# Softmax normalisation moved from the probability rows to the attention output, with transposed reciprocal row sums

A Trainium2 kernel in raw Bass, reviewed for correctness before it was run.

## The reference

~~~python
import numpy as np
import jax
import jax.numpy as jnp
def _softmax(x, axis=-1):
    return jax.nn.softmax(x, axis=axis)
def _gelu(x):
    return jax.nn.gelu(x, approximate=True)
def _silu(x):
    return jax.nn.silu(x)
def _sigmoid(x):
    return jax.nn.sigmoid(x)
def _layernorm(x, axis=-1, eps=1e-05):
    m = jnp.mean(x, axis=axis, keepdims=True)
    v = jnp.var(x, axis=axis, keepdims=True)
    return (x - m) / jnp.sqrt(v + eps)
def _scatter_add(tgt, idx, src, axis=0):
    return tgt.at[idx].add(src)
def _segment_sum(src, seg, n):
    return jax.ops.segment_sum(src, seg, n)
kernel_name = 'mk_seq_preln_d1_jaxref_r8_c625b3'
def setup_inputs(seed: int=0):
    np.random.seed(seed)
    _w = jnp.asarray
    def _L0_attn_setup():
        import jax, jax.numpy as jnp
        import numpy as np
        EMBED = 256
        HEADS = 16
        NOPE = 128
        VDIM = 128
        ROPE = 64
        Q_HEAD = NOPE + ROPE
        KV_RANK = 64
        BASE = 10000.0
        def _rope(x, offset=0):
            d = x.shape[-1]
            n = x.shape[-2]
            theta = BASE ** (-2.0 * jnp.arange(d // 2, dtype=jnp.float32) / d)
            pos = jnp.arange(n, dtype=jnp.float32) + offset
            ang = pos[:, None] * theta[None, :]
            cos, sin = (jnp.cos(ang), jnp.sin(ang))
            x1 = x[..., 0::2]
            x2 = x[..., 1::2]
            o1 = x1 * cos - x2 * sin
            o2 = x1 * sin + x2 * cos
            return jnp.stack([o1, o2], axis=-1).reshape(x.shape)
        key = jax.random.key(seed)
        ks = jax.random.split(key, 6)
        b, n = (2, 256)
        s = lambda fin: 1.0 / np.sqrt(fin)
        return {'x': jax.random.normal(ks[0], (b, n, EMBED), jnp.float32), 'Wqa': jax.random.normal(ks[1], (EMBED, 64), jnp.float32) * s(EMBED), 'Wqb': jax.random.normal(ks[2], (64, HEADS * Q_HEAD), jnp.float32) * s(64), 'Wkva': jax.random.normal(ks[3], (EMBED, KV_RANK + ROPE), jnp.float32) * s(EMBED), 'Wkvb': jax.random.normal(ks[4], (KV_RANK, HEADS * (NOPE + VDIM)), jnp.float32) * s(KV_RANK), 'Wout': jax.random.normal(ks[5], (HEADS * VDIM, EMBED), jnp.float32) * s(HEADS * VDIM)}
    _L0_attn_in = _L0_attn_setup()
    def _L0_ffn_setup():
        import jax, jax.numpy as jnp
        import numpy as np
        TOP_K = 8
        NEG_INF = -1000000000.0
        key = jax.random.key(seed)
        ks = jax.random.split(key, 6)
        B, S, H, I, E, G, GS = (1, 256, 256, 176, 64, 8, 8)
        sc = 0.02
        return {'hidden_states': jax.random.normal(ks[0], (B, S, H), jnp.float32), 'gate_w': jax.random.normal(ks[1], (E, H), jnp.float32) * sc, 'mask_up_w': jax.random.normal(ks[2], (G, H, GS), jnp.float32) * sc, 'gate_proj_w': jax.random.normal(ks[3], (G, I, H), jnp.float32) * sc, 'up_proj_w': jax.random.normal(ks[4], (G, I, H), jnp.float32) * sc, 'down_proj_w': jax.random.normal(ks[5], (G, H, I), jnp.float32) * sc, 'inv_map': jnp.arange(G * GS, dtype=jnp.int64).reshape(G, GS)}
    _L0_ffn_in = _L0_ffn_setup()
    _d = {'L0_attn_x': _L0_attn_in['x'], 'L0_attn_Wqa': _L0_attn_in['Wqa'], 'L0_attn_Wqb': _L0_attn_in['Wqb'], 'L0_attn_Wkva': _L0_attn_in['Wkva'], 'L0_attn_Wkvb': _L0_attn_in['Wkvb'], 'L0_attn_Wout': _L0_attn_in['Wout'], 'L0_ffn_gate_w': _L0_ffn_in['gate_w'], 'L0_ffn_mask_up_w': _L0_ffn_in['mask_up_w'], 'L0_ffn_gate_proj_w': _L0_ffn_in['gate_proj_w'], 'L0_ffn_up_proj_w': _L0_ffn_in['up_proj_w'], 'L0_ffn_down_proj_w': _L0_ffn_in['down_proj_w'], 'L0_ffn_inv_map': _L0_ffn_in['inv_map']}
    _x0 = _d['L0_attn_x']
    _d['L0_attn_x'] = jax.random.normal(jax.random.fold_in(jax.random.key(seed), 1), (4, 1024, 256), dtype=_x0.dtype)
    del _x0
    return _d
def reference(L0_attn_x, L0_attn_Wqa, L0_attn_Wqb, L0_attn_Wkva, L0_attn_Wkvb, L0_attn_Wout, L0_ffn_gate_w, L0_ffn_mask_up_w, L0_ffn_gate_proj_w, L0_ffn_up_proj_w, L0_ffn_down_proj_w, L0_ffn_inv_map):
    def _L0_attn_ref(x, Wqa, Wqb, Wkva, Wkvb, Wout):
        import jax, jax.numpy as jnp
        import numpy as np
        EMBED = 256
        HEADS = 16
        NOPE = 128
        VDIM = 128
        ROPE = 64
        Q_HEAD = NOPE + ROPE
        KV_RANK = 64
        BASE = 10000.0
        def _rope(x, offset=0):
            d = x.shape[-1]
            n = x.shape[-2]
            theta = BASE ** (-2.0 * jnp.arange(d // 2, dtype=jnp.float32) / d)
            pos = jnp.arange(n, dtype=jnp.float32) + offset
            ang = pos[:, None] * theta[None, :]
            cos, sin = (jnp.cos(ang), jnp.sin(ang))
            x1 = x[..., 0::2]
            x2 = x[..., 1::2]
            o1 = x1 * cos - x2 * sin
            o2 = x1 * sin + x2 * cos
            return jnp.stack([o1, o2], axis=-1).reshape(x.shape)
        b, n, _ = x.shape
        q = x @ Wqa @ Wqb
        q = q.reshape(b, n, HEADS, Q_HEAD).transpose(0, 2, 1, 3)
        q_nope, q_pe = (q[..., :NOPE], q[..., NOPE:])
        ckv = x @ Wkva
        compressed, k_pe = (ckv[..., :KV_RANK], ckv[..., KV_RANK:])
        k_pe = jnp.broadcast_to(k_pe[:, None], (b, HEADS, n, ROPE))
        kv = compressed @ Wkvb
        kv = kv.reshape(b, n, HEADS, NOPE + VDIM).transpose(0, 2, 1, 3)
        k_nope, v = (kv[..., :NOPE], kv[..., NOPE:])
        q_pe = _rope(q_pe)
        k_pe = _rope(k_pe)
        qf = jnp.concatenate([q_nope, q_pe], axis=-1)
        kf = jnp.concatenate([k_nope, k_pe], axis=-1)
        scale = 1.0 / np.sqrt(Q_HEAD)
        scores = jnp.einsum('bhnd,bhmd->bhnm', qf, kf) * scale
        causal = jnp.tril(jnp.ones((n, n), dtype=bool))
        scores = jnp.where(causal, scores, jnp.finfo(scores.dtype).min)
        attn = jax.nn.softmax(scores, axis=-1)
        out = jnp.einsum('bhnm,bhmd->bhnd', attn, v)
        out = out.transpose(0, 2, 1, 3).reshape(b, n, HEADS * VDIM)
        return out @ Wout
    def _L0_ffn_ref(hidden_states, gate_w, mask_up_w, gate_proj_w, up_proj_w, down_proj_w, inv_map):
        import jax, jax.numpy as jnp
        import numpy as np
        TOP_K = 8
        NEG_INF = -1000000000.0
        B, S, H = hidden_states.shape
        x = hidden_states.reshape(-1, H)
        N = x.shape[0]
        E = gate_w.shape[0]
        scores = jax.nn.softmax(x @ gate_w.T, axis=-1)
        topk_w, topk_idx = jax.lax.top_k(scores, TOP_K)
        w_e = jnp.zeros((N, E), x.dtype).at[jnp.arange(N)[:, None], topk_idx].add(topk_w)
        flat = w_e[:, inv_map]
        scalar = flat.sum(-1)
        soft = jax.nn.softmax(jnp.where(flat == 0, NEG_INF, flat), axis=-1)
        xg = x[:, None, :] + jnp.einsum('ngi,ghi->ngh', soft, mask_up_w)
        g = jnp.einsum('ngh,gih->ngi', xg, gate_proj_w)
        u = jnp.einsum('ngh,gih->ngi', xg, up_proj_w)
        a = jax.nn.silu(g) * u
        d = jnp.einsum('ngi,ghi->ngh', a, down_proj_w)
        y = jnp.einsum('ng,ngh->nh', scalar, d)
        return y.reshape(B, S, H)
    x = L0_attn_x
    x = x + _L0_attn_ref(_layernorm(x, axis=-1), L0_attn_Wqa, L0_attn_Wqb, L0_attn_Wkva, L0_attn_Wkvb, L0_attn_Wout)
    x = x + _L0_ffn_ref(_layernorm(x, axis=-1), L0_ffn_gate_w, L0_ffn_mask_up_w, L0_ffn_gate_proj_w, L0_ffn_up_proj_w, L0_ffn_down_proj_w, L0_ffn_inv_map)
    return x
_drawn_inputs = setup_inputs
def setup_inputs(seed=0):
    import zlib
    import numpy as np
    out = dict(_drawn_inputs(seed))
    spreads = {}
    factors = {'L0_ffn_gate_w': 8.0,
     'L0_ffn_mask_up_w': 8.0,
     'L0_ffn_gate_proj_w': 8.0,
     'L0_ffn_up_proj_w': 8.0,
     'L0_ffn_down_proj_w': 8.0}
    for name, (base, spread) in spreads.items():
        noise = np.random.default_rng([zlib.crc32(name.encode()), seed]).standard_normal(out[name].shape)
        drawn = base * np.exp(spread * noise) if base else spread * noise
        out[name] = jnp.asarray(drawn.astype(out[name].dtype))
    for name, factor in factors.items():
        out[name] = (out[name] * factor).astype(out[name].dtype)
    return out
~~~

## The kernel before

This version passed the check below.

Parts that the change does not touch are left out, as marked.

~~~python
import numpy as np
import concourse.bass as bass
from concourse import mybir
from contextlib import ExitStack
F32 = mybir.dt.float32
F32R = mybir.dt.float32r
BF16 = mybir.dt.bfloat16
I32 = mybir.dt.int32
ALU = mybir.AluOpType
ACT = mybir.ActivationFunctionType
AX = mybir.AxisListType
B, N, D = 4, 1024, 256
H, NOPE, VD, ROPE = 16, 128, 128, 64
QH = NOPE + ROPE
RANK = 64
P = 128
KC = D // P
NT = N // P
PAIRS = H // 2
SCALE = 1.0 / np.sqrt(QH)
EPS = 1e-5
NEG = -3.0e38
G, GS, I, E, TOPK = 8, 8, 176, 64, 8
GI = G * I
MC = GI // P
GU = 2 * I
QC = 512
NC2 = N // QC
PW = [[(4 * c + j + 1) * P for j in range(4)] for c in range(NC2)]
POFF = [[sum(PW[c][:j]) for j in range(4)] for c in range(NC2)]
PBUF = sum(PW[1])
UNITS = [(0, 0), (1, 0), (0, 1), (1, 1)]
S_BATCH = 4 + 16 * PAIRS
Q_BATCH = 4 + 4 * PAIRS
TU = [4, 4, 8, 8]
T_PAIR = sum(TU)
def mm(nc, out, lhsT, rhs, start, stop):
    return nc.tensor.matmul(out, lhsT, rhs, start=start, stop=stop, skip_group_check=True)
class Spots:
    def __init__(self, tensor):
        self.tensor, self.n = tensor, 0
    def next(self):
# ... lines 43 to 47 left out
def attention_weights(nc, t, ins):
    with ExitStack() as ctx:
        def sb(name, shape, dt=F32):
            return ctx.enter_context(nc.sbuf_tensor(name, shape, dt))
        def sem(name):
            return ctx.enter_context(nc.semaphore(name))
# ... lines 54 to 61 left out
        ps = ctx.enter_context(nc.psum_tensor("wps", [P, 8, 512], F32))
# ... lines 63 to 76 left out
        def _(sp):
# ... lines 78 to 82 left out
            sp.dma_start(wout[:], ins["Wout"].rearrange("(h p) n -> p h n", p=P)).then_inc(loaded, 16)
            sp.dma_start(t.ident[:], ins["ident"]).then_inc(loaded, 16)
            sp.dma_start(mask[:], ins["mask"]).then_inc(loaded, 16)
            sp.dma_start(t.cosT[:], ins["cos"]).then_inc(loaded, 16)
# ... lines 87 to 92 left out
        LOADS = 11
# ... lines 94 to 112 left out
        def _(act):
            act.wait_ge(loaded, 16 * LOADS)
            for k in (0, 1):
# ... lines 116 to 122 left out
                nc.scalar.copy(t.wqa[:, 0, :, 64 * k:64 * k + 64], wqa[:])
            nc.scalar.copy(t.wk[:, 0, :, 64:128], wkva[:, :, 0:RANK]).then_inc(plain_h, 1)
            for h in range(H):
                act.wait_ge(heads_T, h + 1)
                nc.scalar.copy(wT[:, h, :], ps[:, h % 8, 0:3 * P]).then_inc(heads_T_sb, 1)
            for h in range(H):
                r = 64 * (h % 2)
                act.wait_ge(prod, h + 1)
                nc.scalar.mul(wq[:, h // 2, 0, h % 2, 64:128], ps[:, h % 8, 0:RANK], SCALE)
                nc.scalar.copy(t.w2h[r:r + 64, h // 2, :], ps[r:r + 64, h % 8, RANK:RANK + D]).then_inc(prod_h, 1)
        @block.vector
        def _(dve):
# ... lines 135 to 153 left out
            for h in range(H):
# ... lines 155 to 157 left out
                nc.vector.scalar_tensor_tensor(out=wq[:, h // 2, 1, h % 2, 64:128], in0=ps[:, h % 8, 0:RANK],
                                               scalar=float(SCALE), in1=cols.bitcast(F32),
                                               op0=ALU.mult, op1=ALU.subtract)
                nc.vector.tensor_tensor(t.w2l[r:r + 64, h // 2, :], ps[r:r + 64, h % 8, RANK:RANK + D],
                                        t.w2h[r:r + 64, h // 2, :].bitcast(F32), ALU.subtract).then_inc(prod_done, 1)
def attention(nc, t, ins):
    with ExitStack() as ctx:
        def sb(name, shape, dt=F32):
            return ctx.enter_context(nc.sbuf_tensor(name, shape, dt))
        def sem(name):
            return ctx.enter_context(nc.semaphore(name))
        xb = sb("xb", [P, NT, D])
        kTh, kTl = sb("kTh", [P, N], F32R), sb("kTl", [P, N], F32R)
        vh, vl = sb("vh", [P, NT, 192], F32R), sb("vl", [P, NT, 192], F32R)
        xq = sb("xq", [P, N], F32R)
        wqs = sb("wqs", [P, 2, 2, 192], F32R)
        qh, ql = sb("qh", [P, 2, N], F32R), sb("ql", [P, 2, N], F32R)
        psb = sb("psb", [P, 2, PBUF])
        pTh, pTl = sb("pTh", [P, 3, QC], F32R), sb("pTl", [P, 3, QC], F32R)
        osb = sb("osb", [P, PAIRS, N])
        rot1, rot2 = sb("rot1", [P, 2, QC]), sb("rot2", [64, 2, QC])
        nmax, lsum, linv = sb("nmax", [P, 2, 4]), sb("lsum", [P, 2, 4]), sb("linv", [P, 2, 4])
        stats, aggr = sb("stats", [P, NT, 6]), sb("aggr", [P, NT, 2])
        vareps, std, rstd = sb("vareps", [P, NT]), sb("std", [P, NT]), sb("rstd", [P, NT])
        spot_v = Spots(sb("spot_v", [1, 64]))
        xn = psb[:, 0, 0:NT * D].rearrange("p (t d) -> p t d", t=NT)
        banks = ctx.enter_context(nc.psum_tensor("aps", [P, 8, 512], F32))
        sps = banks[:, 0:4, :].rearrange("p (s b) n -> p s b n", s=2)
        tps = banks[:, 4:7, :]
        ops = banks[:, 7, :]
        x_loaded, x_stored = sem("x_loaded"), sem("x_stored")
        zeroed = sem("v_zeroed")
        st1, st2, st3, st4, st5 = (sem("stats_done"), sem("aggr_done"), sem("vareps_done"), sem("std_done"),
                                   sem("rstd_done"))
        xn_ready = sem("xn_ready")
        xT_ps, xT_h, xT_l = sem("xT_ps"), sem("xT_h"), sem("xT_l")
        xq_ps, xq_h, xq_rdy = sem("xq_ps"), sem("xq_h"), sem("xq_ready")
        k_ps, k_rot, k_add, k_high, k_rdy = (sem("k_ps"), sem("k_rotated"), sem("k_added"), sem("k_high"),
                                             sem("k_ready"))
        v_ps, v_h, v_rdy = sem("v_ps"), sem("v_h"), sem("v_ready")
        wq_loaded = sem("wq_loaded")
        q_ps, q_rot, q_add, q_high, q_split = (sem("q_ps"), sem("q_rotated"), sem("q_added"), sem("q_high"),
                                               sem("q_split"))
        s_ready, m_ready, e_done, l_inv, p_norm = (sem("scores_ready"), sem("max_ready"), sem("exp_done"),
                                                   sem("rowsum_inverted"), sem("p_normalised"))
        t_ready, t_high, t_low, pv_done = sem("pT_ready"), sem("pT_high"), sem("pT_low"), sem("pv_done")
        o_sb = sem("o_in_sbuf")
        oh_rdy, ol_rdy, y_used, y_ready, x2_ready = (sem("o_high"), sem("o_low"), sem("o_projected"),
                                                     sem("y_ready"), sem("x2_ready"))
        block = ctx.enter_context(nc.Block())
        x_v = ins["x"].rearrange("b (t p) d -> b p t d", p=P)
        x2_v = t.x2_dram.rearrange("b (t p) d -> b p t d", p=P)
        def s_(v, j):
            return ("s", v, j)
        PROLOGUE = [("q", q, 0) for q in range(4)] + [s_(0, j) for j in range(4)]
        BODY = [[s_(1, j) for j in range(4)],
                [s_(2, j) for j in range(4)],
                [s_(3, 0), ("q", 4, 0), s_(3, 1), ("q", 5, 0), s_(3, 2), ("q", 6, 0), s_(3, 3)],
                [s_(4, 0), s_(4, 1), ("q", 7, 0), s_(4, 2), s_(4, 3)]]
        FLAT = [x for g in BODY for x in g]
        assert len(FLAT) % 2 == 0 and len(PROLOGUE) % 2 == 0 and T_PAIR % 3 == 0
        SLOT = {x: n % 2 for n, x in enumerate(PROLOGUE)}
        BEFORE = {x: PROLOGUE[n - 2] if n >= 2 else None for n, x in enumerate(PROLOGUE)}
        BSLOT = {x: n % 2 for n, x in enumerate(FLAT)}
        BBEFORE = {}
        for n, x in enumerate(FLAT):
            if n >= 2:
                BBEFORE[x] = FLAT[n - 2]
            else:
                k, v, j = FLAT[n - 2]
                BBEFORE[x] = (k, v - 4, j)
        def s_index(v, j):
            return 4 * v + j
        def plan(g):
            first = sum(TU[:g])
            n = TU[g]
            ts = [("t", first + k) for k in range(n)]
            xs = [("x", x) for x in BODY[g]]
# ... lines 236 to 242 left out
        PLAN = [plan(g) for g in range(4)]
# ... lines 244 to 250 left out
        def _(sp):
            with sp.Fori(0, B) as b:
                sp.wait_ge(x_stored, b * 16 + 1)
                sp.dma_start(xb[:], x_v[bass.ds(b, 1)].rearrange("a p t d -> (a p) t d")).then_inc(x_loaded, 16)
                sp.dma_start(wqs[:].bitcast(F32), t.wq_dram[0]).then_inc(wq_loaded, 16)
                with sp.Fori(0, PAIRS) as r:
# ... lines 257 to 260 left out
                sp.wait_ge(x2_ready, b * NT + NT)
                sp.dma_start(x2_v[bass.ds(b, 1)].rearrange("a p t d -> (a p) t d"), xb[:]).then_inc(x_stored, 16)
            sp.wait_ge(x_stored, 16 * B + 1)
        @block.tensor
        def _(pe):
            with pe.Fori(0, B) as b:
# ... lines 267 to 286 left out
                for g in range(2):
# ... lines 288 to 294 left out
                    last.then_inc(v_ps, 1)
                def q_job(slot, q, base):
                    a, c = UNITS[q % 4]
                    if q % 4 == 0:
                        pe.wait_ge(wq_loaded, (b * (PAIRS + 1) + (base[0] if base else 0) + q // 4 + 1) * 16)
                    rhs = xq[:, c * QC:(c + 1) * QC]
                    for wp in range(2):
                        mm(nc, sps[:, slot, 0, :], wqs[:, wp, a, 0:P], rhs, wp == 0, wp == 1)
                    for wp in range(2):
                        last = mm(nc, sps[0:64, slot, 1, :], wqs[:, wp, a, P:192], rhs, wp == 0, wp == 1)
                    last.then_inc(q_ps, 1)
                def s_job(slot, v, j, qbase):
                    a, c = UNITS[v % 4]
                    if j == 0:
                        pe.wait_ge(q_split, qbase + v + 1)
                    w = PW[c][j]
                    tok = slice((4 * c + j) * P, (4 * c + j + 1) * P)
                    segs = [(s, min(QC, w - s)) for s in range(0, w, QC)]
                    for n, (q, ks) in enumerate(((qh, (kTh, kTl)), (ql, (kTh,)))):
                        for i, (s, m) in enumerate(segs):
                            for kk, kt in enumerate(ks):
                                diag = s + m == w
                                last = mm(nc, sps[:, slot, i, 0:m], q[:, a, tok], kt[:, s:s + m],
                                          n == 0 and kk == 0, n == 1 and not diag)
                    i = len(segs) - 1
                    m = segs[i][1]
                    mm(nc, sps[:, slot, i, m - P:m], t.ident_b[:], t.mask_b[:], False, True).then_inc(s_ready, 1)
                def slot_free(before, sbase, qbase):
                    if before is None:
                        return
                    kind, v, j = before
                    if kind == "s":
                        pe.wait_ge(e_done, sbase + s_index(v, j) + 1)
                    else:
                        pe.wait_ge(q_rot, qbase + v + 1)
                sb0, qb0 = b * S_BATCH, b * Q_BATCH
                pe.wait_ge(xq_rdy, b * 2 + 2)
                pe.wait_ge(k_rdy, b * 2 + 2)
                pe.wait_ge(v_rdy, b * 2 + 2)
                for x in PROLOGUE:
                    slot_free(BEFORE[x], sb0, qb0)
                    if x[0] == "q":
                        q_job(SLOT[x], x[1], None)
                    else:
                        s_job(SLOT[x], x[1], x[2], qb0)
                with pe.Fori(0, PAIRS) as r:
                    sbase = pe.snap(b * S_BATCH + r * 16)
                    qbase = pe.snap(b * Q_BATCH + r * 4)
                    tbase = pe.snap(b * (PAIRS * T_PAIR) + r * T_PAIR)
                    obase = pe.snap(b * (PAIRS * 2) + r * 2)
                    def t_job(n):
                        u, kb = t_unit(n)
                        if kb == 0:
                            pe.wait_ge(p_norm, sbase + 4 * u + 4)
                        pe.wait_ge(t_low, tbase + n + 1)
                        for j in range(t_cols(n) // P, 4):
                            off = POFF[UNITS[u][1]][j] + kb * P
                            last = nc.tensor.transpose(tps[:, n % 3, j * P:(j + 1) * P],
                                                       psb[:, u % 2, off:off + P], t.ident[:])
                        last.then_inc(t_ready, 1)
                    def pv_job(n):
                        u, kb = t_unit(n)
                        a, c = UNITS[u]
                        if a == 0 and kb == 0:
                            pe.wait_ge(o_sb, obase + c + 1)
                        pe.wait_ge(t_low, tbase + n + 4)
                        s = t_cols(n)
                        cols = slice(64, 192) if a == 0 else slice(0, P)
                        for i, (v, pt) in enumerate(((vh, pTh), (vl, pTh), (vh, pTl))):
                            last = mm(nc, ops[:, s:QC], v[:, kb, cols], pt[:, n % 3, s:QC],
                                      a == 0 and kb == 0 and i == 0, a == 1 and kb == TU[u] - 1 and i == 2)
                        last.then_inc(pv_done, 1)
                    pending = []
                    for g in range(4):
                        for what, x in PLAN[g]:
                            if what == "x":
                                slot_free(BBEFORE[x], sbase, qbase)
                                if x[0] == "q":
                                    q_job(BSLOT[x], x[1], (r,))
                                else:
                                    s_job(BSLOT[x], x[1], x[2], qbase)
                            else:
                                t_job(x)
                                pending.append(x)
                                if len(pending) > 2:
                                    pv_job(pending.pop(0))
                    for n in pending:
                        pv_job(n)
                pe.wait_ge(e_done, b * S_BATCH + S_BATCH)
                pe.wait_ge(p_norm, b * S_BATCH + S_BATCH)
                pe.wait_ge(o_sb, b * (PAIRS * 2) + PAIRS * 2 + 1)
                for pr in range(PAIRS):
                    pe.wait_ge(ol_rdy, b * PAIRS + pr + 1)
                    for i in range(NT):
                        tok = slice(i * P, (i + 1) * P)
                        for n, (o, w) in enumerate(((qh, t.w2h), (qh, t.w2l), (ql, t.w2h))):
                            last = mm(nc, banks[:, i, 0:D], o[:, pr % 2, tok], w[:, pr, :],
                                      pr == 0 and n == 0, pr == PAIRS - 1 and n == 2)
                        if pr == PAIRS - 1:
                            last.then_inc(y_ready, 1)
# ... lines 395 to 397 left out
        def _(act):
            with act.Fori(0, B) as b:
                act.wait_ge(st3, b + 1)
                nc.scalar.activation(std[:], vareps[:], ACT.Sqrt).then_inc(st4, 1)
                for n in range(4):
                    k, g = n // 2, n % 2
                    act.wait_ge(xT_ps, b * 4 + n + 1)
                    nc.scalar.copy(qh[:, k, g * QC:(g + 1) * QC], banks[:, n, :]).then_inc(xT_h, 1)
                for c in range(NC2):
                    act.wait_ge(xq_ps, b * 2 + c + 1)
                    nc.scalar.copy(xq[:, c * QC:(c + 1) * QC], banks[:, 4 + c, :]).then_inc(xq_h, 1)
                for g in range(2):
                    act.wait_ge(v_ps, b * 2 + g + 1)
# ... lines 411 to 414 left out
                for c in range(NC2):
                    cols = slice(c * QC, (c + 1) * QC)
                    act.wait_ge(k_add, b * 2 + c + 1)
                    nc.scalar.copy(kTh[:, cols], rot1[:, c, :]).then_inc(k_high, 1)
                def q_high_job(q, qbase):
                    a, c = UNITS[q % 4]
                    act.wait_ge(q_add, qbase + q + 1)
                    nc.scalar.copy(qh[:, a, c * QC:(c + 1) * QC], rot1[:, q % 2, :]).then_inc(q_high, 1)
                def exp_job(v, j, sbase):
                    c = UNITS[v % 4][1]
                    off, w = POFF[c][j], PW[c][j]
                    act.wait_ge(m_ready, sbase + s_index(v, j) + 1)
                    slot = BSLOT[s_(v, j)] if v else SLOT[s_(v, j)]
                    nc.scalar.activation(psb[:, v % 2, off:off + w],
                                         sps[:, slot, :, :].rearrange("p b n -> p (b n)")[:, 0:w], ACT.Exp,
                                         bias=nmax[:, v % 2, j:j + 1], scale=1.0,
                                         accum_out=lsum[:, v % 2, j:j + 1]).then_inc(e_done, 1)
                sb0 = b * S_BATCH
                for q in range(4):
                    q_high_job(q, b * Q_BATCH)
                for j in range(4):
                    exp_job(0, j, sb0)
                with act.Fori(0, PAIRS) as r:
                    sbase = act.snap(b * S_BATCH + r * 16)
                    qbase = act.snap(b * Q_BATCH + r * 4)
                    tbase = act.snap(b * (PAIRS * T_PAIR) + r * T_PAIR)
                    obase = act.snap(b * (PAIRS * 2) + r * 2)
                    def high_job(n):
                        s = t_cols(n)
                        act.wait_ge(t_ready, tbase + n + 1)
                        act.wait_ge(pv_done, tbase + n + 1)
                        nc.scalar.copy(pTh[:, n % 3, s:QC], tps[:, n % 3, s:QC]).then_inc(t_high, 1)
                    def o_job(c):
                        act.wait_ge(pv_done, tbase + sum(TU[:2 * c + 2]) + 3)
                        nc.scalar.copy(osb[:, bass.ds(r, 1), c * QC:(c + 1) * QC].rearrange("p a n -> p (a n)"),
                                       ops).then_inc(o_sb, 1)
                    for g in range(4):
                        due = []
                        for what, x in PLAN[g]:
                            for d in due:
                                d[1] -= 1
                            if due and due[0][1] < 0:
                                q_high_job(due.pop(0)[0], qbase)
                            if what == "x" and x[0] == "q":
                                due.append([x[1], 2])
                            if what == "t":
                                high_job(x)
                                if x == sum(TU[:2]) + 2:
                                    o_job(0)
                            elif x[0] == "s":
                                exp_job(x[1], x[2], sbase)
                        for d in due:
                            q_high_job(d[0], qbase)
                    o_job(1)
                act.wait_ge(q_split, b * Q_BATCH + Q_BATCH)
                for pr in range(PAIRS):
                    if pr >= 2:
                        act.wait_ge(y_used, b * (PAIRS - 1) + pr - 1)
                    nc.scalar.copy(qh[:, pr % 2, :], osb[:, pr, :]).then_inc(oh_rdy, 1)
        @block.vector
        def _(dve):
            nc.vector.memset(spot_v.tensor[:], 0.0).then_inc(x_stored, 1)
            nc.vector.memset(vh[:].bitcast(F32), 0.0).then_inc(zeroed, 1)
            nc.vector.memset(vl[:].bitcast(F32), 0.0).then_inc(zeroed, 1)
            nc.vector.memset(nmax[:], 0.0).then_inc(t_low, 3)
            nc.vector.memset(lsum[:], 0.0).then_inc(pv_done, 3)
            nc.vector.memset(linv[:], 0.0).then_inc(o_sb, 1)
            with dve.Fori(0, B) as b:
                dve.wait_ge(x_loaded, b * 16 + 16)
                for i in range(NT):
                    nc.vector.bn_stats(stats[:, i, :], xb[:, i, :]).then_inc(st1, 1)
                vector_waits(nc, spot_v, st1, b * NT + NT)
                for i in range(NT):
                    nc.vector.bn_aggr(aggr[:, i, :], stats[:, i, :]).then_inc(st2, 1)
                dve.wait_ge(st2, b * NT + NT)
                nc.vector.tensor_scalar(vareps[:], aggr[:, :, 1], EPS, None, ALU.add).then_inc(st3, 1)
                dve.wait_ge(st4, b + 1)
                nc.vector.reciprocal(rstd[:], std[:]).then_inc(st5, 1)
                dve.wait_ge(st5, b + 1)
                for i in range(NT):
                    nc.vector.tensor_scalar(xn[:, i, :], xb[:, i, :], aggr[:, i, 0:1], rstd[:, i:i + 1],
                                            ALU.subtract, ALU.mult).then_inc(xn_ready, 1)
                for n in range(4):
                    k, g = n // 2, n % 2
                    dve.wait_ge(xT_h, b * 4 + n + 1)
                    cols = slice(g * QC, (g + 1) * QC)
                    nc.vector.tensor_tensor(ql[:, k, cols], banks[:, n, :], qh[:, k, cols].bitcast(F32),
                                            ALU.subtract).then_inc(xT_l, 1)
# ... lines 503 to 507 left out
                for c in range(NC2):
                    cols = slice(c * QC, (c + 1) * QC)
                    kb = (6, 0)[c]
                    dve.wait_ge(k_ps, b * 2 + c + 1)
                    nc.vector.tensor_tensor(rot1[:, c, :], banks[:, kb, :], t.cosT[:, cols], ALU.mult)
                    nc.vector.tensor_tensor(rot2[:, c, :], banks[0:64, kb + 1, :], t.sinT[:, cols],
                                            ALU.mult).then_inc(k_rot, 1)
                for g in range(2):
                    dve.wait_ge(v_h, b * 2 + g + 1)
                    nc.vector.tensor_tensor(vl[:, 4 * g:4 * g + 4, 64:128],
                                            banks[:, 2 + g, 0:256].rearrange("p (t c) -> p t c", t=4),
                                            vh[:, 4 * g:4 * g + 4, 64:128].bitcast(F32), ALU.subtract).then_inc(v_rdy, 1)
                def max_job(v, j, sbase):
                    c = UNITS[v % 4][1]
                    dve.wait_ge(s_ready, sbase + s_index(v, j) + 1)
                    slot = BSLOT[s_(v, j)] if v else SLOT[s_(v, j)]
                    nc.vector.tensor_reduce(out=nmax[:, v % 2, j:j + 1],
                                            in_=sps[:, slot, :, :].rearrange("p b n -> p (b n)")[:, 0:PW[c][j]],
                                            axis=AX.X, op=ALU.max, negate=True).then_inc(m_ready, 1)
                def norm_job(v, j, sbase):
                    dve.wait_ge(e_done, sbase + s_index(v, j) + 1)
                    nc.vector.reciprocal(linv[:, v % 2, j:j + 1], lsum[:, v % 2, j:j + 1]).then_inc(l_inv, 1)
                    c = UNITS[v % 4][1]
                    row = psb[:, v % 2, POFF[c][j]:POFF[c][j] + PW[c][j]]
                    dve.wait_ge(l_inv, sbase + s_index(v, j) + 1)
                    nc.vector.tensor_scalar(row, row, linv[:, v % 2, j:j + 1], None, ALU.mult).then_inc(p_norm, 1)
                def rot_job(slot, q, qbase):
                    c = UNITS[q % 4][1]
                    cols = slice(c * QC, (c + 1) * QC)
                    dve.wait_ge(q_ps, qbase + q + 1)
                    if q >= 2:
                        dve.wait_ge(q_split, qbase + q - 1)
                    nc.vector.tensor_tensor(rot1[:, q % 2, :], sps[:, slot, 0, :], t.cosT[:, cols], ALU.mult)
                    nc.vector.tensor_tensor(rot2[:, q % 2, :], sps[0:64, slot, 1, :], t.sinT[:, cols],
                                            ALU.mult).then_inc(q_rot, 1)
                dve.wait_ge(k_rdy, b * 2 + 2)
                sb0, qb0 = b * S_BATCH, b * Q_BATCH
                for x in PROLOGUE:
                    if x[0] == "q":
                        rot_job(SLOT[x], x[1], qb0)
                    else:
                        max_job(x[1], x[2], sb0)
                for j in range(4):
                    norm_job(0, j, sb0)
                with dve.Fori(0, PAIRS) as r:
                    sbase = dve.snap(b * S_BATCH + r * 16)
                    qbase = dve.snap(b * Q_BATCH + r * 4)
                    tbase = dve.snap(b * (PAIRS * T_PAIR) + r * T_PAIR)
                    def low_job(n):
                        s = t_cols(n)
                        dve.wait_ge(t_high, tbase + n + 1)
                        nc.vector.tensor_tensor(pTl[:, n % 3, s:QC], tps[:, n % 3, s:QC],
                                                pTh[:, n % 3, s:QC].bitcast(F32), ALU.subtract).then_inc(t_low, 1)
                    for g in range(4):
                        due = []
                        for what, x in PLAN[g]:
                            if what == "t":
                                low_job(x)
                                if due:
                                    norm_job(*due.pop(0), sbase)
                            elif x[0] == "q":
                                rot_job(BSLOT[x], x[1], qbase)
                            else:
                                max_job(x[1], x[2], sbase)
                                due.append((x[1], x[2]))
                        for x in due:
                            norm_job(*x, sbase)
                for pr in range(PAIRS):
                    dve.wait_ge(oh_rdy, b * PAIRS + pr + 1)
                    nc.vector.tensor_tensor(ql[:, pr % 2, :], osb[:, pr, :], qh[:, pr % 2, :].bitcast(F32),
                                            ALU.subtract).then_inc(ol_rdy, 1)
                for i in range(NT):
                    dve.wait_ge(y_ready, b * NT + i + 1)
                    nc.vector.tensor_tensor(xb[:, i, :], banks[:, i, 0:D], xb[:, i, :], ALU.add).then_inc(x2_ready, 1)
        @block.gpsimd
        def _(pool):
            def split(buf, oh, ol, added, high, done, n):
                nc.gpsimd.tensor_tensor(rot1[0:64, buf, :], rot1[0:64, buf, :], rot2[:, buf, :], ALU.add)\
                    .then_inc(added, 1)
                pool.wait_ge(high, n + 1)
                nc.gpsimd.tensor_tensor(ol, rot1[:, buf, :], oh.bitcast(F32), ALU.subtract).then_inc(done, 1)
            with pool.Fori(0, B) as b:
                for c in range(NC2):
                    pool.wait_ge(k_rot, b * 2 + c + 1)
                    cols = slice(c * QC, (c + 1) * QC)
                    split(c, kTh[:, cols], kTl[:, cols], k_add, k_high, k_rdy, b * 2 + c)
                def split_job(q, qbase):
                    a, c = UNITS[q % 4]
                    cols = slice(c * QC, (c + 1) * QC)
                    pool.wait_ge(q_rot, qbase + q + 1)
                    split(q % 2, qh[:, a, cols], ql[:, a, cols], q_add, q_high, q_split, qbase + q)
                for q in range(4):
                    split_job(q, b * Q_BATCH)
                with pool.Fori(0, PAIRS) as r:
                    qbase = pool.snap(b * Q_BATCH + r * 4)
                    for q in range(4, 8):
                        split_job(q, qbase)
def ffn(nc, t, ins, out):
    NG = B
    with ExitStack() as ctx:
        def sb(name, shape, dt=F32):
            return ctx.enter_context(nc.sbuf_tensor(name, shape, dt))
        def sem(name):
            return ctx.enter_context(nc.semaphore(name))
        raw = sb("f_raw", [P, 3, MC * D])
        wth, wtl = sb("wth", [P, KC, 2 * GI], F32R), sb("wtl", [P, KC, 2 * GI], F32R)
        dh, dl = sb("dh", [P, MC, D], F32R), sb("dl", [P, MC, D], F32R)
# ... lines 615 to 641 left out
        banks = ctx.enter_context(nc.psum_tensor("fps", [P, 8, 512], F32))
# ... lines 643 to 655 left out
        LOADS = 4 + G + 4 + G
# ... lines 657 to 660 left out
        WJOBS = [("w", w, k, m, min(4, MC - m)) for w in range(2) for k in range(KC) for m in range(0, MC, 4)]
# ... lines 662 to 675 left out
        def _(sp):
# ... lines 677 to 688 left out
            with sp.Fori(0, NG) as b:
                sp.wait_ge(x_stored, b * (16 * NT) + 1)
                sp.dma_start(x2[:], x2_v[bass.ds(b, 1)].rearrange("a p t d -> (a p) t d")).then_inc(x_loaded, 16)
                for i in range(NT):
                    sp.wait_ge(o_ready, b * NT + i + 1)
# ... lines 694 to 696 left out
        N_LOADED = 16 * (2 + 2 * G + 4)
# ... lines 698 to 807 left out
        def _(act):
            for j, job in enumerate(WJOBS):
                act.wait_ge(w_ps, j + 1)
                nc.scalar.copy(w_dest(job, True), w_bank(j)).then_inc(w_h, 1)
            for q in range(2):
                act.wait_ge(mw_ps, q + 1)
                if q >= 1:
                    act.wait_ge(mw_rdy, q)
                nc.scalar.copy(mwh[:], banks[:, 6 + q, 0:GU]).then_inc(mw_h, 1)
            with act.Fori(0, NG) as b:
                act.wait_ge(st3, b + 1)
                nc.scalar.activation(std[:], vareps[:], ACT.Sqrt).then_inc(st4, 1)
                for n in range(4):
                    k, g = n // 2, n % 2
                    act.wait_ge(xT_ps, b * 4 + n + 1)
                    nc.scalar.copy(xTh[:, k, g * QC:(g + 1) * QC], banks[:, n, :]).then_inc(xT_h, 1)
                act.wait_ge(lg_sub, b + 1)
                nc.scalar.activation(sc, lg, ACT.Exp).then_inc(lg_exp, 1)
                act.wait_ge(wT_ps, b + 1)
                nc.scalar.copy(wselT[:].rearrange("p a n -> p (a n)"), banks[:, 5, :]).then_inc(wT_sb, 1)
                act.wait_ge(fl_sub, b + 1)
                nc.scalar.activation(sc, lg, ACT.Exp).then_inc(fl_exp, 1)
                for n in range(4):
                    q, hh = n // 2, n % 2
                    act.wait_ge(sT_ps, b * 4 + n + 1)
                    nc.scalar.copy(sT[:, q, hh * QC:(hh + 1) * QC], banks[:, (7, 0, 1, 2)[n], :]).then_inc(sT_rdy, 1)
                def high(i):
                    for q in range(3):
# ... lines 836 to 850 left out
        def _(dve):
            dve.wait_ge(loaded, N_LOADED)
            for c in range(4):
                nc.vector.tensor_copy(mu4[:, :, :, c * GS:(c + 1) * GS], mu_raw[:]).then_inc(mu_rdy, 1)
            nc.vector.memset(spot_v.tensor[:], 0.0).then_inc(x_stored, 1)
            nc.vector.memset(mw[:].bitcast(F32), 0.0)
            nc.vector.tensor_copy(inv_f[:], inv_raw[:].rearrange("p (e w) -> p e w", w=words)[:, :, 0]).then_inc(chain, 1)
            dve.wait_ge(chain, 1)
            nc.vector.tensor_scalar(inv_n[:], inv_f[:], 0.0, float(E), ALU.is_lt, ALU.mult).then_inc(chain, 1)
            dve.wait_ge(chain, 2)
            nc.vector.tensor_tensor(inv_f[:], inv_f[:], inv_n[:], ALU.add).then_inc(chain, 1)
# ... lines 862 to 868 left out
            for q in range(2):
                dve.wait_ge(mw_h, q + 1)
                nc.vector.tensor_tensor(mwl[:], banks[:, 6 + q, 0:GU], mwh[:].bitcast(F32), ALU.subtract).then_inc(chain, 1)
                dve.wait_ge(chain, 4 + 2 * q)
                nc.vector.tensor_scalar(mwl[:], mwl[:], hl_mask[:, 1:2], None, ALU.mult).then_inc(chain, 1)
                dve.wait_ge(chain, 5 + 2 * q)
                for gg in range(4):
# ... lines 876 to 881 left out
            with dve.Fori(0, NG) as b:
# ... lines 883 to 896 left out
                dve.wait_ge(st2, b * NT + NT)
                nc.vector.tensor_scalar(vareps[:], aggr[:, :, 1], EPS, None, ALU.add).then_inc(st3, 1)
                dve.wait_ge(st4, b + 1)
                step(nc.vector.reciprocal(rstd[:], std[:]))
                for i in range(NT):
                    nc.vector.tensor_scalar(xn[:, i, :], x2[:, i, :], aggr[:, i, 0:1], rstd[:, i:i + 1],
                                            ALU.subtract, ALU.mult).then_inc(xn_ready, 1)
                for n in range(4):
                    k, g = n // 2, n % 2
# ... lines 906 to 943 left out
                nc.vector.tensor_copy(sst.rearrange("p m (r h s) -> p m r h s", r=2, h=2)[:, :, :, 0, :],
                                      soft_h[:].bitcast(F32).unsqueeze(2).to_broadcast([P, NT * G, 2, GS])).then_inc(soft_rdy, 1)
                for r in range(2):
                    nc.vector.tensor_tensor(sst[:, :, (2 * r + 1) * GS:(2 * r + 2) * GS], scf, soft_h[:].bitcast(F32),
# ... lines 948 to 972 left out
def build(nc, ins, out):
    with ExitStack() as ctx:
        t = Shared()
        t.wq_dram = nc.dram_tensor("wq_scratch", [PAIRS + 1, P, 2, 2, 192], F32, kind="Internal").ap()
        t.x2_dram = nc.dram_tensor("x2_scratch", [B, N, D], F32, kind="Internal").ap()
        t.ident = ctx.enter_context(nc.sbuf_tensor("ident", [P, P], F32))
        with ExitStack() as at:
            def sb(name, shape, dt=F32):
                return at.enter_context(nc.sbuf_tensor(name, shape, dt))
# ... lines 982 to 1003 left out
def kernel(L0_attn_x, L0_attn_Wqa, L0_attn_Wqb, L0_attn_Wkva, L0_attn_Wkvb, L0_attn_Wout, L0_ffn_gate_w,
# ... lines 1005 to 1015 left out
    for k, v in arrays.items():
        ins[k] = nc.dram_tensor(f"in_{k}", v.shape, mybir.dt.from_np(v.dtype), kind="ExternalInput").ap()
        feed[f"in_{k}"] = v
    out = nc.dram_tensor("out", (B, N, D), F32, kind="ExternalOutput").ap()
# ... lines 1020 to 1023 left out
~~~

## The change

The Vector engine used to multiply every exponentiated score row by its reciprocal row sum before the transposes. This version leaves the probabilities unnormalised and scales the much smaller output as it leaves PSUM. GpSimd spreads each head's reciprocals over 64 columns, the tensor engine transposes them into a free score slot, and ScalarE copies them to `linv_b`. The Vector engine then forms `ops * linv_b` into `osb`, and transposes may start as soon as a unit's exponentials exist.

~~~diff
--- before.py
+++ after.py
@@ -176,8 +176,10 @@
         pTh, pTl = sb("pTh", [P, 3, QC], F32R), sb("pTl", [P, 3, QC], F32R)
         osb = sb("osb", [P, PAIRS, N])
         rot1, rot2 = sb("rot1", [P, 2, QC]), sb("rot2", [64, 2, QC])
         nmax, lsum, linv = sb("nmax", [P, 2, 4]), sb("lsum", [P, 2, 4]), sb("linv", [P, 2, 4])
+        lrep, ones = sb("lrep", [P, 4, P]), sb("ones", [P, 4])
+        linv_b = sb("linv_b", [P, 2, QC])
         stats, aggr = sb("stats", [P, NT, 6]), sb("aggr", [P, NT, 2])
         vareps, std, rstd = sb("vareps", [P, NT]), sb("std", [P, NT]), sb("rstd", [P, NT])
         spot_v = Spots(sb("spot_v", [1, 64]))
         xn = psb[:, 0, 0:NT * D].rearrange("p (t d) -> p t d", t=NT)
@@ -197,10 +199,11 @@
         v_ps, v_h, v_rdy = sem("v_ps"), sem("v_h"), sem("v_ready")
         wq_loaded = sem("wq_loaded")
         q_ps, q_rot, q_add, q_high, q_split = (sem("q_ps"), sem("q_rotated"), sem("q_added"), sem("q_high"),
                                                sem("q_split"))
-        s_ready, m_ready, e_done, l_inv, p_norm = (sem("scores_ready"), sem("max_ready"), sem("exp_done"),
-                                                   sem("rowsum_inverted"), sem("p_normalised"))
+        s_ready, m_ready, e_done = sem("scores_ready"), sem("max_ready"), sem("exp_done")
+        l_inv, l_rep, l_ps, l_sb = (sem("rowsums_inverted"), sem("inverses_repeated"), sem("inverses_ps"),
+                                    sem("inverses_sb"))
         t_ready, t_high, t_low, pv_done = sem("pT_ready"), sem("pT_high"), sem("pT_low"), sem("pv_done")
         o_sb = sem("o_in_sbuf")
         oh_rdy, ol_rdy, y_used, y_ready, x2_ready = (sem("o_high"), sem("o_low"), sem("o_projected"),
                                                      sem("y_ready"), sem("x2_ready"))
@@ -210,11 +213,11 @@
         def s_(v, j):
             return ("s", v, j)
         PROLOGUE = [("q", q, 0) for q in range(4)] + [s_(0, j) for j in range(4)]
         BODY = [[s_(1, j) for j in range(4)],
-                [s_(2, j) for j in range(4)],
+                [s_(2, 0), s_(2, 1), s_(2, 2), ("l", 0, 0), s_(2, 3)],
                 [s_(3, 0), ("q", 4, 0), s_(3, 1), ("q", 5, 0), s_(3, 2), ("q", 6, 0), s_(3, 3)],
-                [s_(4, 0), s_(4, 1), ("q", 7, 0), s_(4, 2), s_(4, 3)]]
+                [s_(4, 0), s_(4, 1), ("q", 7, 0), ("l", 1, 0), s_(4, 2), s_(4, 3)]]
         FLAT = [x for g in BODY for x in g]
         assert len(FLAT) % 2 == 0 and len(PROLOGUE) % 2 == 0 and T_PAIR % 3 == 0
         SLOT = {x: n % 2 for n, x in enumerate(PROLOGUE)}
         BEFORE = {x: PROLOGUE[n - 2] if n >= 2 else None for n, x in enumerate(PROLOGUE)}
@@ -318,16 +321,18 @@
                                           n == 0 and kk == 0, n == 1 and not diag)
                     i = len(segs) - 1
                     m = segs[i][1]
                     mm(nc, sps[:, slot, i, m - P:m], t.ident_b[:], t.mask_b[:], False, True).then_inc(s_ready, 1)
-                def slot_free(before, sbase, qbase):
+                def slot_free(before, sbase, qbase, obase=None):
                     if before is None:
                         return
                     kind, v, j = before
                     if kind == "s":
                         pe.wait_ge(e_done, sbase + s_index(v, j) + 1)
+                    elif kind == "q":
+                        pe.wait_ge(q_rot, qbase + v + 1)
                     else:
-                        pe.wait_ge(q_rot, qbase + v + 1)
+                        pe.wait_ge(l_sb, obase + v + 1)
                 sb0, qb0 = b * S_BATCH, b * Q_BATCH
                 pe.wait_ge(xq_rdy, b * 2 + 2)
                 pe.wait_ge(k_rdy, b * 2 + 2)
                 pe.wait_ge(v_rdy, b * 2 + 2)
@@ -344,9 +349,9 @@
                     obase = pe.snap(b * (PAIRS * 2) + r * 2)
                     def t_job(n):
                         u, kb = t_unit(n)
                         if kb == 0:
-                            pe.wait_ge(p_norm, sbase + 4 * u + 4)
+                            pe.wait_ge(e_done, sbase + 4 * u + 4)
                         pe.wait_ge(t_low, tbase + n + 1)
                         for j in range(t_cols(n) // P, 4):
                             off = POFF[UNITS[u][1]][j] + kb * P
                             last = nc.tensor.transpose(tps[:, n % 3, j * P:(j + 1) * P],
@@ -367,11 +372,17 @@
                     pending = []
                     for g in range(4):
                         for what, x in PLAN[g]:
                             if what == "x":
-                                slot_free(BBEFORE[x], sbase, qbase)
+                                slot_free(BBEFORE[x], sbase, qbase, obase)
                                 if x[0] == "q":
                                     q_job(BSLOT[x], x[1], (r,))
+                                elif x[0] == "l":
+                                    pe.wait_ge(l_rep, 2 * obase + 2 * x[1] + 3)
+                                    for j in range(4):
+                                        last = nc.tensor.transpose(sps[:, BSLOT[x], 0, j * P:(j + 1) * P],
+                                                                   lrep[:, j, :], t.ident[:])
+                                    last.then_inc(l_ps, 1)
                                 else:
                                     s_job(BSLOT[x], x[1], x[2], qbase)
                             else:
                                 t_job(x)
@@ -380,9 +391,8 @@
                                     pv_job(pending.pop(0))
                     for n in pending:
                         pv_job(n)
                 pe.wait_ge(e_done, b * S_BATCH + S_BATCH)
-                pe.wait_ge(p_norm, b * S_BATCH + S_BATCH)
                 pe.wait_ge(o_sb, b * (PAIRS * 2) + PAIRS * 2 + 1)
                 for pr in range(PAIRS):
                     pe.wait_ge(ol_rdy, b * PAIRS + pr + 1)
                     for i in range(NT):
@@ -443,12 +453,12 @@
                         s = t_cols(n)
                         act.wait_ge(t_ready, tbase + n + 1)
                         act.wait_ge(pv_done, tbase + n + 1)
                         nc.scalar.copy(pTh[:, n % 3, s:QC], tps[:, n % 3, s:QC]).then_inc(t_high, 1)
-                    def o_job(c):
-                        act.wait_ge(pv_done, tbase + sum(TU[:2 * c + 2]) + 3)
-                        nc.scalar.copy(osb[:, bass.ds(r, 1), c * QC:(c + 1) * QC].rearrange("p a n -> p (a n)"),
-                                       ops).then_inc(o_sb, 1)
+                    def l_job(c):
+                        act.wait_ge(l_ps, obase + c + 2)
+                        slot = BSLOT[("l", c, 0)]
+                        nc.scalar.copy(linv_b[:, c, :], sps[:, slot, 0, :]).then_inc(l_sb, 1)
                     for g in range(4):
                         due = []
                         for what, x in PLAN[g]:
                             for d in due:
@@ -458,15 +468,14 @@
                             if what == "x" and x[0] == "q":
                                 due.append([x[1], 2])
                             if what == "t":
                                 high_job(x)
-                                if x == sum(TU[:2]) + 2:
-                                    o_job(0)
+                            elif x[0] == "l":
+                                l_job(x[1])
                             elif x[0] == "s":
                                 exp_job(x[1], x[2], sbase)
                         for d in due:
                             q_high_job(d[0], qbase)
-                    o_job(1)
                 act.wait_ge(q_split, b * Q_BATCH + Q_BATCH)
                 for pr in range(PAIRS):
                     if pr >= 2:
                         act.wait_ge(y_used, b * (PAIRS - 1) + pr - 1)
@@ -478,8 +487,9 @@
             nc.vector.memset(vl[:].bitcast(F32), 0.0).then_inc(zeroed, 1)
             nc.vector.memset(nmax[:], 0.0).then_inc(t_low, 3)
             nc.vector.memset(lsum[:], 0.0).then_inc(pv_done, 3)
             nc.vector.memset(linv[:], 0.0).then_inc(o_sb, 1)
+            nc.vector.memset(linv_b[:], 0.0).then_inc(l_ps, 1)
             with dve.Fori(0, B) as b:
                 dve.wait_ge(x_loaded, b * 16 + 16)
                 for i in range(NT):
                     nc.vector.bn_stats(stats[:, i, :], xb[:, i, :]).then_inc(st1, 1)
@@ -523,15 +533,13 @@
                     slot = BSLOT[s_(v, j)] if v else SLOT[s_(v, j)]
                     nc.vector.tensor_reduce(out=nmax[:, v % 2, j:j + 1],
                                             in_=sps[:, slot, :, :].rearrange("p b n -> p (b n)")[:, 0:PW[c][j]],
                                             axis=AX.X, op=ALU.max, negate=True).then_inc(m_ready, 1)
-                def norm_job(v, j, sbase):
-                    dve.wait_ge(e_done, sbase + s_index(v, j) + 1)
-                    nc.vector.reciprocal(linv[:, v % 2, j:j + 1], lsum[:, v % 2, j:j + 1]).then_inc(l_inv, 1)
-                    c = UNITS[v % 4][1]
-                    row = psb[:, v % 2, POFF[c][j]:POFF[c][j] + PW[c][j]]
-                    dve.wait_ge(l_inv, sbase + s_index(v, j) + 1)
-                    nc.vector.tensor_scalar(row, row, linv[:, v % 2, j:j + 1], None, ALU.mult).then_inc(p_norm, 1)
+                def inv_job(v, sbase, rep=None):
+                    dve.wait_ge(e_done, sbase + s_index(v, 3) + 1)
+                    if rep is not None:
+                        dve.wait_ge(l_rep, rep)
+                    nc.vector.reciprocal(linv[:, v % 2, :], lsum[:, v % 2, :]).then_inc(l_inv, 1)
                 def rot_job(slot, q, qbase):
                     c = UNITS[q % 4][1]
                     cols = slice(c * QC, (c + 1) * QC)
                     dve.wait_ge(q_ps, qbase + q + 1)
@@ -546,33 +554,42 @@
                     if x[0] == "q":
                         rot_job(SLOT[x], x[1], qb0)
                     else:
                         max_job(x[1], x[2], sb0)
-                for j in range(4):
-                    norm_job(0, j, sb0)
+                inv_job(0, sb0)
                 with dve.Fori(0, PAIRS) as r:
                     sbase = dve.snap(b * S_BATCH + r * 16)
                     qbase = dve.snap(b * Q_BATCH + r * 4)
                     tbase = dve.snap(b * (PAIRS * T_PAIR) + r * T_PAIR)
+                    obase = dve.snap(b * (PAIRS * 2) + r * 2)
+                    rbase = dve.snap(b * (PAIRS * 4) + r * 4)
                     def low_job(n):
                         s = t_cols(n)
                         dve.wait_ge(t_high, tbase + n + 1)
                         nc.vector.tensor_tensor(pTl[:, n % 3, s:QC], tps[:, n % 3, s:QC],
                                                 pTh[:, n % 3, s:QC].bitcast(F32), ALU.subtract).then_inc(t_low, 1)
+                    def o_job(c):
+                        dve.wait_ge(pv_done, tbase + sum(TU[:2 * c + 2]) + 3)
+                        dve.wait_ge(l_sb, obase + c + 1)
+                        nc.vector.tensor_tensor(osb[:, bass.ds(r, 1), c * QC:(c + 1) * QC]
+                                                .rearrange("p a n -> p (a n)"),
+                                                ops, linv_b[:, c, :], ALU.mult).then_inc(o_sb, 1)
                     for g in range(4):
-                        due = []
+                        seen = 0
                         for what, x in PLAN[g]:
                             if what == "t":
                                 low_job(x)
-                                if due:
-                                    norm_job(*due.pop(0), sbase)
+                                if x == sum(TU[:2]) + 1:
+                                    o_job(0)
+                                seen += 1
+                                if seen == 1 and g > 0:
+                                    inv_job(g, sbase, rbase + g)
                             elif x[0] == "q":
                                 rot_job(BSLOT[x], x[1], qbase)
-                            else:
+                            elif x[0] == "s":
                                 max_job(x[1], x[2], sbase)
-                                due.append((x[1], x[2]))
-                        for x in due:
-                            norm_job(*x, sbase)
+                    inv_job(4, sbase, rbase + 4)
+                    o_job(1)
                 for pr in range(PAIRS):
                     dve.wait_ge(oh_rdy, b * PAIRS + pr + 1)
                     nc.vector.tensor_tensor(ql[:, pr % 2, :], osb[:, pr, :], qh[:, pr % 2, :].bitcast(F32),
                                             ALU.subtract).then_inc(ol_rdy, 1)
@@ -585,8 +602,10 @@
                 nc.gpsimd.tensor_tensor(rot1[0:64, buf, :], rot1[0:64, buf, :], rot2[:, buf, :], ALU.add)\
                     .then_inc(added, 1)
                 pool.wait_ge(high, n + 1)
                 nc.gpsimd.tensor_tensor(ol, rot1[:, buf, :], oh.bitcast(F32), ALU.subtract).then_inc(done, 1)
+            nc.gpsimd.memset(ones[:], 1.0).then_inc(l_rep, 1)
+            pool.wait_ge(l_rep, 1)
             with pool.Fori(0, B) as b:
                 for c in range(NC2):
                     pool.wait_ge(k_rot, b * 2 + c + 1)
                     cols = slice(c * QC, (c + 1) * QC)
@@ -599,10 +618,26 @@
                 for q in range(4):
                     split_job(q, b * Q_BATCH)
                 with pool.Fori(0, PAIRS) as r:
                     qbase = pool.snap(b * Q_BATCH + r * 4)
-                    for q in range(4, 8):
+                    ubase = pool.snap(b * (PAIRS * 4 + 1) + r * 4)
+                    def rep_job(u):
+                        a, c = UNITS[u]
+                        pool.wait_ge(l_inv, ubase + u + 1)
+                        if a == 0:
+                            pool.wait_ge(l_ps, rbase_o + c)
+                        nc.gpsimd.tensor_tensor(lrep[:, :, 64 * a:64 * a + 64],
+                                                linv[:, u % 2, :].unsqueeze(2).to_broadcast([P, 4, 64]),
+                                                ones[:].unsqueeze(2).to_broadcast([P, 4, 64]), ALU.mult)\
+                            .then_inc(l_rep, 1)
+                    rbase_o = pool.snap(b * (PAIRS * 2) + r * 2 + 1)
+                    rep_job(0)
+                    rep_job(1)
+                    rep_job(2)
+                    for q in range(4, 7):
                         split_job(q, qbase)
+                    rep_job(3)
+                    split_job(7, qbase)
 def ffn(nc, t, ins, out):
     NG = B
     with ExitStack() as ctx:
         def sb(name, shape, dt=F32):
~~~

## The check

The check is the build for the chip, then a run in the instruction-level simulator with its race detector on. The run must end, and the outputs must be finite and agree with the reference within bounds. The ways it can end:

A. it passes
B. a data race: two accesses to the same memory (SBUF, PSUM or DRAM) that nothing orders, a PSUM bank conflict among them
C. a semaphore race: a wait that different increments can meet, or an increment or clear that is not ordered with a wait and can change what the wait sees
D. deadlock or hang: instructions wait on each other for ever, whether the build finds the cycle, the simulator stops, or the run times out
E. NaN or inf turns up in an output or on the way
F. wrong values: finite, but they differ from the reference by more than the check allows
G. a read of memory that was never written or still holds another tile's data, or an access out of bounds
H. the build refuses the kernel: no space, an operand or instruction that the hardware rules do not allow, or a check of the builder such as low-precision accumulation
I. the chip stops the program with an error

## The review, before the run

**Layout.** For `a == 0`, `v[:, kb, 64:192]` puts the head on output partitions 0–63; for `a == 1` it lands on 64–127. `rep_job` fills `lrep[:, :, 64*a:64*a+64]`, so the transpose gives partition = value column and free index = j·128 + query. `t_job` uses the same column order in `ops`. Units 2c and 2c+1 supply chunk c, which agrees with `linv_b[:, c, :]`. Both halves of `lrep` are written before its first read.

**Score slots.** FLAT now has 22 entries, still even. `("l",0,0)` is entry 7 and `("l",1,0)` entry 19, both in slot 1.
- Each waits for `e_done` of the entry two before (s(2,1) and s(4,1)).
- The next users, s(3,0) and s(4,3), wait `l_sb` at `obase + v + 1`.
- The wrap still ends on s(4,2), s(4,3), matching the prologue's slots. Score groups restart with start=True.

**`l_rep`.** One from the `ones` memset, then 4 per pair and 32 per batch. PE waits `2*obase + 2c + 3`, which is 1 + 32b + 4r + 2 or + 4: both heads of the chunk. DVE's `rbase + g` means that unit g−2 has been replicated. For g = 1 that is the previous pair's unit 3, or the memset alone in the first trip.

**`l_inv`.** 33 per batch: one in the prologue and 32 in the pairs. `ubase = 33b + 4r` agrees. The spare `inv_job(4)` of the last pair is counted and never replicated.

**`l_ps`, `l_sb`, `o_sb`.** `l_ps` starts at 1 and gains 16 per batch; ACT's `obase + c + 2` and Pool's `rbase_o + c` agree. PE's first increment depends on Pool having seen the DVE increment, so the wait is unambiguous. `o_sb` starts at 1, gains two per pair, and PE's waits are unchanged.

**Reuse of buffers.**
- `lsum`: `inv_job(v)` reads it in group v. ACT overwrites it in exp(v+2), which waits `m_ready` from a DVE maximum later in program order.
- `linv`: guarded by the `l_rep` waits. The prologue's `inv_job(0)` has none, but the previous `inv_job(4)` already waited for unit 2.
- `lrep`: `a == 0` waits for the previous transposes; `a == 1` follows on Pool.
- `linv_b`: its next writer waits for PE, which passed the relevant `o_sb` wait first.
- `psb`: ACT passes every `t_ready` of unit v−2 before exp(v). The next batch's `xn` follows DVE's `e_done` wait in `inv_job(4)`.

**Least trusted place: `osb`.** Its writer moves from ACT to DVE, and ACT's final `nc.scalar.copy(qh[:, pr % 2, :], osb[:, pr, :])` has no direct `o_sb` wait. Pairs 0–6 are ordered by `m_ready` waits in later pairs. For pair 7, `o_job(0)` precedes DVE's last maxima. `o_job(1)` precedes PE's full `o_sb` wait, and ACT's pr = 7 copy waits `y_used` at 7b + 6, which PE raises only after that wait. At pr = 0 and 1, ACT may overlap `o_job(1)`, but on other addresses.

**Deadlock.** `o_job(0)` comes after low 9 and needs pv 7, which PE issues right after transpose 9. pv 8, after transpose 10, needs that `o_sb`. The l0 job needs `inv_job(1)`, after low 4. The omitted interleave would have to put four x jobs before the first transpose to break this. rep(3) sits behind split 6; ACT issues q_high 6 by the end of group 2, before l1. Split 4 sits behind rep(2), whose inverse follows low 8, ahead of ACT's delayed q_high 4.

**Numerics and build.** Each row sum is at least about 1 because the maximum contributes exp(0), so the reciprocals are finite. Post-scaling keeps the relative precision of the high/low products. Additional SBUF is about 6 KB per partition on an estimated 165 KB, inside the roughly 208 KB that the Trainium skill's SBUF page gives as usable. GpSimd touches only SBUF. The zero-step broadcasts on GpSimd and `2 * obase` are ordinary but new here.

Chances: A 0.86, B 0.05, C 0.01, D 0.03, E 0.005, F 0.015, G 0.01, H 0.015, I 0.005.

Forecast: A

## The result

The version passed the check.

## Why

The version passes because the new chain (`linv`, `lrep`, PSUM, `linv_b`, `osb`) has an order at each hand-over, by a direct wait or through other waits, and the counts hold on every trip. The slips named below were not run.

**Semaphore totals.** `l_inv` gains 33 per batch: one from the prologue's `inv_job(0, sb0)` and 32 from the pairs, the spare `inv_job(4, ...)` of the last pair included. `ubase = pool.snap(b * (PAIRS * 4 + 1) + r * 4)` carries that extra one. With 32 in its place, Pool's first wait of batch 1 would ask for 33, already reached by the spare, and could read `linv` before the new prologue inverse.

`l_rep` starts at 1 and gains 4 per pair, while `obase` advances by 2. Hence `pe.wait_ge(l_rep, 2 * obase + 2 * x[1] + 3)`. At b = 0, r = 1, chunk 0 it asks for 7. With plain `obase` it would ask for 5, which pair 0 already supplied, and the transposes would not wait for the new `lrep`.

**Reuse of `linv` and `lrep`.** `inv_job(g, sbase, rbase + g)` lets DVE overwrite a half of `linv` only after unit g−2 is replicated. Before Pool starts a new chunk, `pool.wait_ge(l_ps, rbase_o + c)` shows that the previous chunk's transposes have ended.

**Score slots.** FLAT grows by two entries to 22, so alternate slots still wrap onto s(4,2) and s(4,3) as in the prologue. Both "l" jobs use slot 1. Their successors s(3,0) and s(4,3) wait `l_sb`, through the new branch in `slot_free`. One added entry would have failed `assert len(FLAT) % 2 == 0`.

**Place of `o_job(0)`.** PE issues transpose 10, then pv 8, then transpose 11; pv 8 waits for `o_sb`. DVE runs `o_job(0)` after low 9, at `if x == sum(TU[:2]) + 1:`, and it needs pv 0–7, which PE places before transpose 10 and none of which waits for this `o_job(0)`. Had it stood after low 11, DVE would wait at low 11 for transpose 11, held behind pv 8 on PE, while pv 8 waits for the `o_job(0)` that stands later on DVE: a deadlock.

**Removed `p_norm`.** The transposes need only the exponentials now, so `e_done` at `sbase + 4 * u + 4` is enough. Before ACT overwrites a half of `psb`, its `high_job` waits have covered all transposes of that half.

**`osb` written by DVE.** ACT has no direct `o_sb` wait. Earlier pairs are ordered through `m_ready`. Pair 7's second half is ordered through PE's full `o_sb` wait and `y_used`.

**Numbers.** The lane layout agrees: head a = 0 takes columns 64:192 of `v`, placing it on partitions 0–63; a = 1 falls on 64–127; `lrep` is filled at `64 * a`. Each row's maximum contributes exp(0), so no row sum is near zero.

**Not settled.** The body of `plan` and the `y_used` increment are left out above. That `("l", 0, 0)` never precedes its group's first transpose, and that `y_used` follows the `o_sb` wait, are therefore supported by the pass and the visible context, not by a line that can be quoted. The pass does not separate these arguments from one another.

## On a chip

No chip run is shown, so speed is open: GpSimd's new two-input multiplies read SBUF through an interface shared with VectorE, which the Trainium skill's SBUF page says can make one engine block the other; by the waits in the code this should cost time, not order. That skill's ScalarE page also reports measured Exp errors of up to 165 ULP on trn2 for inputs in [1,2), and nothing shown says whether the simulator reproduces them.

## The review in hindsight

The forecast of A was right. What decided it was counting each new semaphore from its initial value over pair and batch: 33 for `l_inv`, 32 plus one for `l_rep`, 16 plus one for `l_ps`, together with numbering the 22 FLAT entries. It then closed the `osb` hand-over, where the writing engine changed and no direct wait exists, through `m_ready` and `y_used`.

One link was left unstated. The review traced rep(3) behind split 6 and split 4 behind rep(2), but not split 7 behind rep(3). ACT's `q_high_job` for q = 7 needs that split, which needs `inv_job(3)`, which follows low 16. It is safe if ACT's high 16 precedes q_high 7. As q_high 7 comes at the start of the third item after the q7 job, or at the end of the group, only an interleave with q7, the "l" job and s(4,2) all ahead of the group's first transpose would break it, and that one would already stop the "l" job. The conclusion stands.

The statement about `y_used` rests on an increment that is left out above; the review gave it without that caveat.

## What to carry to other kernels

When a step moves to another engine or later in a pipeline, list every order that the removed wait gave and find a line that still gives each one. Count each new semaphore from its initial value over all loop levels, spare prologue and last-trip increments included, and check that the base in the wait grows at the same rate. When a job joins an alternating slot schedule, renumber the whole schedule and follow each slot's next user. Check that an evacuation stands before the first job on its engine that depends on the accumulator being free, and after every job on that engine that the accumulation itself needs.
